# Partition-major node layout inside each 512-row group: DMA views, histogram indices, and the partial last group

A Trainium2 kernel in raw Bass, reviewed for correctness before it was run.

## The reference

~~~python
import numpy as np
import jax
import jax.numpy as jnp
def _softmax(x, axis=-1):
    return jax.nn.softmax(x, axis=axis)
def _gelu(x):
    return jax.nn.gelu(x, approximate=True)
def _silu(x):
    return jax.nn.silu(x)
def _sigmoid(x):
    return jax.nn.sigmoid(x)
def _layernorm(x, axis=-1, eps=1e-05):
    m = jnp.mean(x, axis=axis, keepdims=True)
    v = jnp.var(x, axis=axis, keepdims=True)
    return (x - m) / jnp.sqrt(v + eps)
def _scatter_add(tgt, idx, src, axis=0):
    return tgt.at[idx].add(src)
def _segment_sum(src, seg, n):
    return jax.ops.segment_sum(src, seg, n)
kernel_name = 'mk_gnn_preln_d4_gnn_r64_5a35c5'
def setup_inputs(seed: int=0):
    np.random.seed(seed)
    _w = jnp.asarray
    def _rec_inputs():
        import jax
        import jax.numpy as jnp
        _gk = jax.random.key(seed)
        x = -0.0002117 + 1 * jax.random.normal(jax.random.fold_in(_gk, 1), (10000, 512), jnp.float32)
        src = jax.random.randint(jax.random.fold_in(_gk, 2), (5000,), 0, 10000, jnp.int32)
        dst = jax.random.randint(jax.random.fold_in(_gk, 3), (5000,), 0, 10000, jnp.int32)
        _o = jnp.argsort(dst, stable=True)
        src = src[_o]
        dst = dst[_o]
        edge_attr_128 = 0.000276752 + 1.00001 * jax.random.normal(jax.random.fold_in(_gk, 11), (5000, 128), jnp.float32)
        edge_type_8 = jax.random.randint(jax.random.fold_in(_gk, 13), (5000,), 0, 8, jnp.int32)
        edge_weight = jax.random.uniform(jax.random.fold_in(_gk, 14), (5000,), jnp.float32, 0.0, 0.999999)
        return (x, src, dst, edge_attr_128, edge_type_8, edge_weight)
    x, src, dst, edge_attr_128, edge_type_8, edge_weight = _rec_inputs()
    def _L0_gnn_setup():
        import jax, jax.numpy as jnp
        import numpy as np
        N_NODES = 50000
        N_EDGES = 2000
        F_NODE = 512
        F_EDGE = 128
        IN_SZ = F_NODE + F_EDGE
        HID = IN_SZ * 2
        IN2 = F_NODE + HID
        def _glorot(key, shape):
            fan_in, fan_out = shape
            lim = (6.0 / (fan_in + fan_out)) ** 0.5
            return jax.random.uniform(key, shape, jnp.float32, -lim, lim)
        key = jax.random.key(seed)
        ks = jax.random.split(key, 12)
        x = jax.random.normal(ks[0], (N_NODES, F_NODE), jnp.float32)
        edge_index = jax.random.randint(ks[1], (2, N_EDGES), 0, N_NODES, jnp.int64)
        edge_attr = jax.random.normal(ks[2], (N_EDGES, F_EDGE), jnp.float32)
        W1 = _glorot(ks[3], (IN_SZ, HID))
        b1 = jnp.zeros((HID,), jnp.float32)
        W2 = _glorot(ks[4], (HID, HID))
        b2 = jnp.zeros((HID,), jnp.float32)
        W3 = _glorot(ks[5], (IN2, IN_SZ))
        b3 = jnp.zeros((IN_SZ,), jnp.float32)
        W4 = _glorot(ks[6], (IN_SZ, F_NODE))
        b4 = jnp.zeros((F_NODE,), jnp.float32)
        return {'x': x, 'edge_index': edge_index, 'edge_attr': edge_attr, 'W1': W1, 'b1': b1, 'W2': W2, 'b2': b2, 'W3': W3, 'b3': b3, 'W4': W4, 'b4': b4}
    _L0_gnn_all = _L0_gnn_setup()
    _L0_gnn_in = {k: v for k, v in _L0_gnn_all.items() if k in ('W1', 'b1', 'W2', 'b2', 'W3', 'b3', 'W4', 'b4')}
    del _L0_gnn_all
    def _L1_gnn_setup():
        import jax, jax.numpy as jnp
        import numpy as np
        N, IN_DIM, H, D, E = (50000, 512, 8, 64, 12500)
        NEG_SLOPE = 0.2
        LN_EPS = 1e-05
        key = jax.random.key(seed)
        ks = jax.random.split(key, 8)
        x = jax.random.normal(ks[0], (N, IN_DIM), dtype=jnp.float32)
        edge_index = jax.random.randint(ks[1], (2, E), 0, N, dtype=jnp.int64)
        edge_type = jax.random.randint(ks[2], (E,), 0, 8, dtype=jnp.int64)
        edge_weight = jax.random.uniform(ks[3], (E,), dtype=jnp.float32)
        W = jax.random.normal(ks[4], (H * D, IN_DIM), dtype=jnp.float32) * (1.0 / np.sqrt(IN_DIM))
        a_src = jax.random.normal(ks[5], (H, D), dtype=jnp.float32) * (1.0 / np.sqrt(D))
        a_dst = jax.random.normal(ks[6], (H, D), dtype=jnp.float32) * (1.0 / np.sqrt(D))
        et_emb = jax.random.normal(ks[7], (8, H), dtype=jnp.float32)
        ln_gamma = jnp.ones((H * D,), dtype=jnp.float32)
        ln_beta = jnp.zeros((H * D,), dtype=jnp.float32)
        return {'x': x, 'edge_index': edge_index, 'edge_type': edge_type, 'edge_weight': edge_weight, 'W': W, 'a_src': a_src, 'a_dst': a_dst, 'et_emb': et_emb, 'ln_gamma': ln_gamma, 'ln_beta': ln_beta}
    _L1_gnn_all = _L1_gnn_setup()
    _L1_gnn_in = {k: v for k, v in _L1_gnn_all.items() if k in ('W', 'a_src', 'a_dst', 'et_emb', 'ln_gamma', 'ln_beta')}
    del _L1_gnn_all
    def _L2_gnn_setup():
        import jax, jax.numpy as jnp
        import numpy as np
        N_NODES = 50000
        N_EDGES = 6250
        IN_DIM = 512
        OUT_DIM = 512
        key = jax.random.key(seed)
        k1, k2, k3, k4 = jax.random.split(key, 4)
        x = jax.random.normal(k1, (N_NODES, IN_DIM), dtype=jnp.float32)
        edge_index = jax.random.randint(k2, (2, N_EDGES), 0, N_NODES, dtype=jnp.int64)
        W = jax.random.normal(k3, (OUT_DIM, IN_DIM), dtype=jnp.float32) / np.sqrt(IN_DIM)
        b = jax.random.normal(k4, (OUT_DIM,), dtype=jnp.float32) * 0.01
        return {'x': x, 'edge_index': edge_index, 'W': W, 'b': b}
    _L2_gnn_all = _L2_gnn_setup()
    _L2_gnn_in = {k: v for k, v in _L2_gnn_all.items() if k in ('W', 'b')}
    del _L2_gnn_all
    def _L3_gnn_setup():
        import jax, jax.numpy as jnp
        import numpy as np
        N = 100000
        E = 12500
        IN_FEATS = 512
        N_HIDDEN = 128
        key = jax.random.key(seed)
        k1, k2, k3, k4, k5, k6 = jax.random.split(key, 6)
        inputs = jax.random.normal(k1, (N, IN_FEATS), dtype=jnp.float32)
        edge_index = jax.random.randint(k2, (2, E), 0, N, dtype=jnp.int64)
        edge_attr = jax.random.uniform(k3, (E,), dtype=jnp.float32)
        s_gcn = jnp.sqrt(6.0 / (IN_FEATS + N_HIDDEN)).astype(jnp.float32)
        W_gcn = jax.random.uniform(k4, (IN_FEATS, N_HIDDEN), dtype=jnp.float32, minval=-s_gcn, maxval=s_gcn)
        b_gcn = jnp.zeros((N_HIDDEN,), dtype=jnp.float32)
        s_fc = jnp.sqrt(6.0 / (N_HIDDEN + IN_FEATS)).astype(jnp.float32)
        W_fc = jax.random.uniform(k5, (IN_FEATS, N_HIDDEN), dtype=jnp.float32, minval=-s_fc, maxval=s_fc)
        b_fc = jax.random.uniform(k6, (IN_FEATS,), dtype=jnp.float32, minval=-1.0 / np.sqrt(N_HIDDEN), maxval=1.0 / np.sqrt(N_HIDDEN))
        return {'inputs': inputs, 'edge_index': edge_index, 'edge_attr': edge_attr, 'W_gcn': W_gcn, 'b_gcn': b_gcn, 'W_fc': W_fc, 'b_fc': b_fc}
    _L3_gnn_all = _L3_gnn_setup()
    _L3_gnn_in = {k: v for k, v in _L3_gnn_all.items() if k in ('W_gcn', 'b_gcn', 'W_fc', 'b_fc')}
    del _L3_gnn_all
    return {'x': x, 'src': src, 'dst': dst, 'edge_attr_128': edge_attr_128, 'edge_type_8': edge_type_8, 'edge_weight': edge_weight, 'L0_gnn_W1': _L0_gnn_in['W1'], 'L0_gnn_b1': _L0_gnn_in['b1'], 'L0_gnn_W2': _L0_gnn_in['W2'], 'L0_gnn_b2': _L0_gnn_in['b2'], 'L0_gnn_W3': _L0_gnn_in['W3'], 'L0_gnn_b3': _L0_gnn_in['b3'], 'L0_gnn_W4': _L0_gnn_in['W4'], 'L0_gnn_b4': _L0_gnn_in['b4'], 'L1_gnn_W': _L1_gnn_in['W'], 'L1_gnn_a_src': _L1_gnn_in['a_src'], 'L1_gnn_a_dst': _L1_gnn_in['a_dst'], 'L1_gnn_et_emb': _L1_gnn_in['et_emb'], 'L1_gnn_ln_gamma': _L1_gnn_in['ln_gamma'], 'L1_gnn_ln_beta': _L1_gnn_in['ln_beta'], 'L2_gnn_W': _L2_gnn_in['W'], 'L2_gnn_b': _L2_gnn_in['b'], 'L3_gnn_W_gcn': _L3_gnn_in['W_gcn'], 'L3_gnn_b_gcn': _L3_gnn_in['b_gcn'], 'L3_gnn_W_fc': _L3_gnn_in['W_fc'], 'L3_gnn_b_fc': _L3_gnn_in['b_fc']}
def reference(x, src, dst, edge_attr_128, edge_type_8, edge_weight, L0_gnn_W1, L0_gnn_b1, L0_gnn_W2, L0_gnn_b2, L0_gnn_W3, L0_gnn_b3, L0_gnn_W4, L0_gnn_b4, L1_gnn_W, L1_gnn_a_src, L1_gnn_a_dst, L1_gnn_et_emb, L1_gnn_ln_gamma, L1_gnn_ln_beta, L2_gnn_W, L2_gnn_b, L3_gnn_W_gcn, L3_gnn_b_gcn, L3_gnn_W_fc, L3_gnn_b_fc):
    import jax
    import jax.numpy as jnp
    def _L0_gnn_ref(x, edge_index, edge_attr, W1, b1, W2, b2, W3, b3, W4, b4):
        import jax, jax.numpy as jnp
        import numpy as np
        N_NODES = 50000
        N_EDGES = 2000
        F_NODE = 512
        F_EDGE = 128
        IN_SZ = F_NODE + F_EDGE
        HID = IN_SZ * 2
        IN2 = F_NODE + HID
        def _glorot(key, shape):
            fan_in, fan_out = shape
            lim = (6.0 / (fan_in + fan_out)) ** 0.5
            return jax.random.uniform(key, shape, jnp.float32, -lim, lim)
        row, col = (edge_index[0], edge_index[1])
        h = jnp.concatenate([x[row], edge_attr], axis=1)
        h = jax.nn.relu(h @ W1 + b1) @ W2 + b2
        n = x.shape[0]
        sums = jax.ops.segment_sum(h, col, num_segments=n)
        cnt = jax.ops.segment_sum(jnp.ones((h.shape[0],), h.dtype), col, num_segments=n)
        agg = sums / jnp.maximum(cnt, 1.0)[:, None]
        z = jnp.concatenate([x, agg], axis=1)
        return jax.nn.relu(z @ W3 + b3) @ W4 + b4
    def _L1_gnn_ref(x, edge_index, edge_type, edge_weight, W, a_src, a_dst, et_emb, ln_gamma, ln_beta):
        import jax, jax.numpy as jnp
        import numpy as np
        N, IN_DIM, H, D, E = (50000, 512, 8, 64, 12500)
        NEG_SLOPE = 0.2
        LN_EPS = 1e-05
        n, h_, d_ = (x.shape[0], a_src.shape[0], a_src.shape[1])
        h = (x @ W.T).reshape(n, h_, d_)
        src, dst = (edge_index[0], edge_index[1])
        h_src = h[src]
        e_src = jnp.einsum('ehd,hd->eh', h_src, a_src)
        e_dst = jnp.einsum('ehd,hd->eh', h[dst], a_dst)
        e = jax.nn.leaky_relu(e_src + e_dst, NEG_SLOPE)
        e = e * (1.0 + et_emb[edge_type])
        e = e * edge_weight[:, None]
        e_max = jnp.zeros((n, h_), x.dtype).at[dst].max(e)
        e = jnp.exp(e - e_max[dst])
        e_sum = jnp.zeros((n, h_), x.dtype).at[dst].add(e)
        alpha = e / (e_sum[dst] + 1e-10)
        msg = h_src * alpha[:, :, None]
        out = jnp.zeros((n, h_, d_), x.dtype).at[dst].add(msg).reshape(n, h_ * d_)
        out = out + x
        mu = jnp.mean(out, axis=-1, keepdims=True)
        var = jnp.var(out, axis=-1, keepdims=True)
        return (out - mu) / jnp.sqrt(var + LN_EPS) * ln_gamma + ln_beta
    def _L2_gnn_ref(x, edge_index, W, b):
        import jax, jax.numpy as jnp
        import numpy as np
        N_NODES = 50000
        N_EDGES = 6250
        IN_DIM = 512
        OUT_DIM = 512
        n = x.shape[0]
        loops = jnp.arange(n, dtype=edge_index.dtype)
        row = jnp.concatenate([edge_index[0], loops])
        col = jnp.concatenate([edge_index[1], loops])
        deg = jax.ops.segment_sum(jnp.ones(row.shape[0], dtype=x.dtype), row, num_segments=n)
        dis = jax.lax.rsqrt(deg)
        norm = dis[row] * dis[col]
        h = x @ W.T + b
        out = jax.ops.segment_sum(norm[:, None] * h[row], col, num_segments=n)
        return jax.nn.relu(out)
    def _L3_gnn_ref(inputs, edge_index, edge_attr, W_gcn, b_gcn, W_fc, b_fc):
        import jax, jax.numpy as jnp
        import numpy as np
        N = 100000
        E = 12500
        IN_FEATS = 512
        N_HIDDEN = 128
        x = inputs @ W_gcn
        src, dst = (edge_index[0], edge_index[1])
        msg = x[src] * edge_attr[:, None]
        h = jax.ops.segment_sum(msg, dst, num_segments=inputs.shape[0]) + b_gcn
        return h @ W_fc.T + b_fc
    edge_index = jnp.stack([src, dst])
    h = jnp.maximum(_layernorm(x, axis=-1), 0.0)
    x = x + _L0_gnn_ref(h, edge_index, edge_attr_128, L0_gnn_W1, L0_gnn_b1, L0_gnn_W2, L0_gnn_b2, L0_gnn_W3, L0_gnn_b3, L0_gnn_W4, L0_gnn_b4)
    h = jnp.maximum(_layernorm(x, axis=-1), 0.0)
    x = x + _L1_gnn_ref(h, edge_index, edge_type_8, edge_weight, L1_gnn_W, L1_gnn_a_src, L1_gnn_a_dst, L1_gnn_et_emb, L1_gnn_ln_gamma, L1_gnn_ln_beta)
    h = jnp.maximum(_layernorm(x, axis=-1), 0.0)
    x = x + _L2_gnn_ref(h, edge_index, L2_gnn_W, L2_gnn_b)
    h = jnp.maximum(_layernorm(x, axis=-1), 0.0)
    x = x + _L3_gnn_ref(h, edge_index, edge_weight, L3_gnn_W_gcn, L3_gnn_b_gcn, L3_gnn_W_fc, L3_gnn_b_fc)
    return x
_drawn_inputs = setup_inputs
def setup_inputs(seed=0):
    import zlib
    import numpy as np
    out = dict(_drawn_inputs(seed))
    spreads = {'L0_gnn_b1': (0.0, 0.292),
     'L0_gnn_b2': (0.0, 0.1),
     'L0_gnn_b3': (0.0, 0.1),
     'L0_gnn_b4': (0.0, 0.1),
     'L1_gnn_ln_gamma': (1.0, 0.2),
     'L1_gnn_ln_beta': (0.0, 0.1),
     'L3_gnn_b_gcn': (0.0, 0.1)}
    factors = {'L1_gnn_a_src': 3.888, 'L1_gnn_a_dst': 4.362, 'L1_gnn_et_emb': 3.053, 'L2_gnn_b': 8.0}
    for name, (base, spread) in spreads.items():
        noise = np.random.default_rng([zlib.crc32(name.encode()), seed]).standard_normal(out[name].shape)
        drawn = base * np.exp(spread * noise) if base else spread * noise
        out[name] = jnp.asarray(drawn.astype(out[name].dtype))
    for name, factor in factors.items():
        out[name] = (out[name] * factor).astype(out[name].dtype)
    return out
~~~

## The kernel before

This version passed the check below.

Parts that the change does not touch are left out, as marked.

~~~python
import concourse.bass as bass
from concourse import mybir
from contextlib import ExitStack
F32 = mybir.dt.float32
F32R = mybir.dt.float32r
I32 = mybir.dt.int32
U32 = mybir.dt.uint32
U16 = mybir.dt.uint16
ALU = mybir.AluOpType
ACT = mybir.ActivationFunctionType
P = 128
NODES = 10000
EDGES = 5000
F = 512
FE = 128
IN = F + FE
HID = 2 * IN
KF = F // P
KI = IN // P
KH = HID // P
HEADS = 8
HD = F // HEADS
GW = F // 2
HALF = IN // 2
GROUP = 4
NEW = P - 1
ET = 40
EG = ET // GROUP
ER = EG // 2
NT = 80
NG = NT // GROUP
NR = NG // 2
ROWS_E = ET * P
ROWS_N = NT * P
EPS = 1e-5
XW = F + 4
FAR = 1.0e6
assert ET * NEW >= EDGES and NT * P >= NODES and (ET - 1) * NEW < EDGES
def group_rows(table, g, cols):
    return table[bass.ds(g * (GROUP * P), GROUP * P), 0:cols].rearrange("(j p) f -> p j f", p=P)
def tiles(x, width=F):
    return [x[:, i // GROUP, i % GROUP, 0:width] for i in range(2 * GROUP)]
def over(ap, shape):
    return ap.broadcast_to(shape)
def layer_norm_stats(dve, rows, st, steps, base, var_ready):
    for i, row in enumerate(rows):
        dve.bn_stats(st["raw"][:, i, :], row).then_inc(steps, 1)
    dve.wait_ge(steps, base + len(rows))
    dve.sem_inc(st["go"], 1)
    for i in range(len(rows)):
        dve.bn_aggr(st["mv"][:, i, :], st["raw"][:, i, :]).then_inc(var_ready, 1)
def layer_norm_std(act, st, eps):
    return act.activation(st["std"][:, :], st["mv"][:, :, 1], ACT.Sqrt, bias=eps[:, 0:1])
def layer_norm_scale(dve, st, steps, base, norm_ready, times=None):
    dve.reciprocal(st["rstd"][:, :], st["std"][:, :]).then_inc(steps, 1)
    dve.wait_ge(steps, base)
    if times is not None:
        dve.tensor_tensor(st["rstd"][:, :], st["rstd"][:, :], times, ALU.mult).then_inc(steps, 1)
        dve.wait_ge(steps, base + 1)
    dve.scalar_tensor_tensor(out=st["shift"][:, :], in0=st["mv"][:, :, 0], scalar=-1.0, in1=st["rstd"][:, :],
                             op0=ALU.mult, op1=ALU.mult).then_inc(norm_ready, 1)
def relu_norm(act, out, x, st, i):
    return act.activation(out, x, ACT.Relu, bias=st["shift"][:, i:i + 1], scale=st["rstd"][:, i:i + 1])
class Core:
    def __init__(self, nc):
        self.nc = nc
        self.whole = ExitStack()
        self.sems = []
    def run(self, build, *args):
        self.sems = []
        build(self.nc, self, *args)
        self.nc.clear_and_free_semaphores(self.sems)
        self.nc.all_engine_barrier()
    def sem(self, name):
        self.sems.append(self.nc.alloc_semaphore(name))
        return self.sems[-1]
    def sb(self, stack, name, shape, dt=F32):
        return stack.enter_context(self.nc.sbuf_tensor(name, shape, dt))
    def ps(self, stack, name, shape):
        return stack.enter_context(self.nc.psum_tensor(name, shape, F32))
    def stats(self, stack, name):
        return {"go": self.sem(name + "_lngo"), "raw": self.sb(stack, name + "_raw", [P, 2 * GROUP, 6]),
                "mv": self.sb(stack, name + "_mv", [P, 2 * GROUP, 2]),
                "std": self.sb(stack, name + "_std", [P, 2 * GROUP]),
# ... lines 85 to 92 left out
def three(pe, out, a, b, first, last):
    (ah, al), (bh, bl) = a, b
    pe.matmul(out, ah, bh, start=first, stop=False)
    pe.matmul(out, ah, bl, start=False, stop=False)
    return pe.matmul(out, al, bh, start=False, stop=last)
def prepare(nc, core, a, keep, l0):
    sem = core.sem
    idx_loaded, small_loaded, w1_loaded, rows_loaded, packed = (sem("a_" + n) for n in ("idx", "small", "w1", "rows", "packed"))
    w3_loaded = [sem(f"a_w3p{q}") for q in range(5)]
    w2_loaded = [sem("a_w2l0"), sem("a_w2l1")]
    iota_ready, zero_ready, ident_ready, dve_step = sem("a_iota"), sem("a_zero"), sem("a_ident"), sem("a_dve")
    onehot_ready, hist_read, hist_done = sem("a_onehot"), sem("a_hist_read"), sem("a_hist")
    count_ready, root_ready = sem("a_count"), sem("a_root")
    w3_hi, w3_lo, w2_hi, w2_lo, w1_hi, w1_lo, b2_hi, b2_lo = (
        sem("a_" + n) for n in ("w3hi", "w3lo", "w2hi", "w2lo", "w1hi", "w1lo", "b2hi", "b2lo"))
    fold_ready, fold_hi, fold_lo, c2_ready = sem("a_fold"), sem("a_fold_hi"), sem("a_fold_lo"), sem("a_c2")
    assert EG == KH
    QR = ROWS_E // 4
    with ExitStack() as st:
        sb = lambda n, s, d=F32: core.sb(st, "a_" + n, s, d)
        dst_i, nxt_i, src_i, typ_i = (sb(n, [P, ET], I32) for n in ("dst", "nxt", "src", "typ"))
        wgt = sb("wgt", [P, ET])
        emb = sb("emb", [P, HEADS * HEADS])
        hl = sb("hl", [P, 4, ET], I32)
        last = sb("last", [P, ET])
        val = sb("val", [P, ET])
        iota_i = sb("iotai", [P, P], I32)
        iota_f = sb("iotaf", [P, P])
        slot_i = sb("sloti", [P, ET], I32)
        pick = sb("pick", [P, ET])
        term = sb("term", [P, ET, HEADS])
        onehot = sb("onehot", [P, 4, GROUP, P])
        zeros = sb("zeros", [P, P])
        found = sb("found", [P, NT])
        root = sb("root", [P, NT])
        rows32 = sb("rows32", [P, QR], I32)
        raw = sb("raw", [P, KI * HID])
        W2m = sb("W2m", [P, 2, KH, P])
        W2h, W2l = sb("W2h", [P, 2, KH, P], F32R), sb("W2l", [P, 2, KH, P], F32R)
        b2c = sb("b2c", [P, KH])
# ... lines 133 to 147 left out
        with nc.Block() as block:
# ... lines 149 to 217 left out
            def _(dve):
                n = 0
                def step(ins):
                    nonlocal n
                    n += 1
                    ins.then_inc(dve_step, 1)
                    dve.wait_ge(dve_step, n)
                def spread(q):
                    dve.wait_ge(rows_loaded, 16 * (q + 1))
                    dve.tensor_copy(keep["rows"][:, q * QR:(q + 1) * QR], rows32[:, :]).then_inc(packed, 1)
                step(dve.memset(keep["eps"][:, :], EPS))
                dve.wait_ge(iota_ready, 2)
                dve.wait_ge(idx_loaded, 16 * 6)
                step(dve.tensor_copy(iota_f[:, :], iota_i[:, :]))
                for k, ids in enumerate((src_i, dst_i)):
                    step(dve.tensor_scalar(hl[:, 2 * k, :], ids[:, :], 127, None, ALU.bitwise_and))
                    step(dve.tensor_scalar(hl[:, 2 * k + 1, :], ids[:, :], 7, None, ALU.logical_shift_right))
                step(dve.tensor_tensor(last[:, :], dst_i[:, :], nxt_i[:, :], ALU.not_equal))
                step(dve.tensor_tensor(val[:, :], last[:, :], slot_i[:, :], ALU.mult))
                spread(0)
                dve.wait_ge(b2_hi, 1)
                dve.tensor_tensor(b2l[:, :, :], over(b2c[:, :].unsqueeze(2), [P, KH, P]), b2h[:, :, :].bitcast(F32),
                                  ALU.subtract).then_inc(b2_lo, 1)
                spread(1)
                def split(it, b):
                    dve.wait_ge(w2_hi, it * 2 + (b + 1))
                    dve.tensor_tensor(W2l[:, b, :, :], W2m[:, b, :, :], W2h[:, b, :, :].bitcast(F32), ALU.subtract).then_inc(w2_lo, 1)
                split(0, 0)
                for q in range(5):
                    dve.wait_ge(w3_hi, q + 1)
                    dve.tensor_tensor(W3l[:, 2 * q:2 * q + 2, :], W3raw[:, 2 * q:2 * q + 2, :],
                                      W3h[:, 2 * q:2 * q + 2, :].bitcast(F32), ALU.subtract).then_inc(w3_lo, 1)
                    if q in (1, 3):
                        spread(q // 2 + 2)
                def body(it, b, more):
# ... lines 253 to 256 left out
                    for q, (part, width) in enumerate(((0, P), (1, NT), (2, P), (3, NT))):
                        cols = over(hl[:, part, bass.ds(g * GROUP, GROUP)].unsqueeze(2), [P, GROUP, width])
                        dve.tensor_tensor(onehot[:, q, :, 0:width], over(iota_f[:, 0:width].unsqueeze(1), [P, GROUP, width]),
                                          cols, ALU.is_equal).then_inc(onehot_ready, 1)
                    dve.wait_ge(onehot_ready, g * 5 + 4)
                    dve.tensor_tensor(onehot[:, 3, :, 0:NT], onehot[:, 3, :, 0:NT],
# ... lines 263 to 270 left out
                def factors(types):
                    if 0 in types:
                        step(dve.memset(fac, 1.0))
                    for k in types:
                        step(dve.tensor_scalar(pick[:, :], typ_i[:, :], float(k), None, ALU.is_equal))
                        step(dve.tensor_tensor(term[:, :, :], over(pick[:, :].unsqueeze(2), [P, ET, HEADS]),
                                               over(emb[:, k * HEADS:(k + 1) * HEADS].unsqueeze(1), [P, ET, HEADS]), ALU.mult))
                        step(dve.tensor_tensor(fac, fac, term[:, :, :], ALU.add))
                    if HEADS - 1 in types:
                        step(dve.tensor_tensor(fac, fac, over(wgt[:, :].unsqueeze(2), [P, ET, HEADS]), ALU.mult))
# ... lines 281 to 288 left out
                dve.wait_ge(hist_done, 1)
                dve.tensor_scalar(found[:, :], hist[:, 0, 0:NT], 1.0, None, ALU.add).then_inc(count_ready, 1)
                dve.wait_ge(root_ready, 1)
                step(dve.reciprocal(keep["dis"][:, 0:NT], root[:, :]))
# ... lines 293 to 346 left out
def layer0_edges(nc, core, a, keep, l0, T0):
# ... lines 348 to 361 left out
    with ExitStack() as st:
        sb = lambda n, s, d=F32: core.sb(st, "b_" + n, s, d)
        X = sb("X", [P, 2, GROUP, F])
# ... lines 365 to 368 left out
        R = sb("R", [P, GROUP * P])
# ... lines 370 to 375 left out
        T = sb("T", [P, IN])
# ... lines 377 to 381 left out
        SW = (HALF, HALF + 2)
        with nc.Block() as block:
            @block.gpsimd
            def _(pool):
                with pool.Fori(0, ER + 1) as r:
# ... lines 387 to 390 left out
                    for i in range(2 * GROUP):
                        pool.indirect_dma_start(X[:, i // GROUP, i % GROUP, :], None, a["x"][:, :],
                                                bass.IndirectOffsetOnAxis(idx[:, i:i + 1], 0),
                                                bounds_check=NODES - 1, oob_is_err=False).then_inc(x_loaded[i // GROUP], 16)
                    pool.wait_ge(x_loaded[0], r * 64 + 64)
                    pool.wait_ge(x_loaded[1], r * 64 + 64)
# ... lines 397 to 480 left out
            def _(dve):
                dve.memset(ones[:, :], 1.0).then_inc(dve_init, 1)
                dve.wait_ge(dve_init, 1)
                dve.tensor_copy(Yh[:, :, IN:IN + 2], over(ones[:, :].unsqueeze(1), [P, 2, 2])).then_inc(dve_init, 1)
                dve.tensor_scalar(Yl[:, :, IN:IN + 2], over(ones[:, :].unsqueeze(1), [P, 2, 2]), 0.0, None, ALU.mult).then_inc(dve_init, 1)
                dve.memset(carry[:, :], 0.0).then_inc(dve_init, 1)
                def norm(r):
# ... lines 488 to 613 left out
Z_SLOT = ((0, 1), (2, 3), (4,), ())
def layer0_nodes(nc, core, a, keep, T0, x1):
# ... lines 616 to 626 left out
    TPR = 2 * (KF + KI)
    GT = 2 * GROUP
    with ExitStack() as st:
        sb = lambda n, s, d=F32: core.sb(st, "c_" + n, s, d)
        X = sb("X", [P, 2, GROUP, F])
        XB = sb("XB", [P, 2, GROUP, F])
        G = sb("G", [P, 2, GROUP, IN])
        idx = sb("idx", [P, GT], I32)
        stt = core.stats(st, "c")
        hTh, hTl = sb("hTh", [P, 2, KF, GROUP * P], F32R), sb("hTl", [P, 2, KF, GROUP * P], F32R)
        U = sb("U", [P, 2, GROUP, IN])
        R = sb("R", [P, 2, GROUP * P])
        zh, zl = sb("zh", [P, 2, KI, GROUP * P], F32R), sb("zl", [P, 2, KI, GROUP * P], F32R)
        W3h, W3l = sb("W3h", [P, KF, IN], F32R), sb("W3l", [P, KF, IN], F32R)
        W4h, W4l = sb("W4h", [P, KI, F], F32R), sb("W4l", [P, KI, F], F32R)
        b3, b4 = sb("b3", [P, KI]), sb("b4", [P, F])
        tp = core.ps(st, "c_tp_ps", [P, 2, 512])
        u = core.ps(st, "c_u_ps", [P, 4, 512])
        o = core.ps(st, "c_o_ps", [P, 2, 512])
        W3raw = U[:, 0, :, :]
        W4raw = U[:, 1, :, :].rearrange("p j n -> p (j n)").rearrange("p (k n) -> p k n", k=KI)
        with nc.Block() as block:
            @block.sync
            def _(sp):
                def load(g, b):
                    sp.dma_start(X[:, b, :, :], group_rows(a["x"], g, F)).then_inc(x_loaded[b], 16)
                def load_last(buf, b, sems):
                    at = (NG - 1) * GROUP * P
                    left = NODES - at
                    for j in range((left + P - 1) // P):
                        n = min(P, left - j * P)
                        sp.dma_start(buf[0:n, b, j, :], a["x"][at + j * P:at + j * P + n, :]).then_inc(sems[b], 16)
                def residual(g, b):
                    sp.dma_start(XB[:, b, :, :], group_rows(a["x"], g, F)).then_inc(res_loaded[b], 16)
                def store(r, g, b):
                    sp.wait_ge(o_out, r * GT + (4 * b + 4 + 2))
                    sp.dma_start(group_rows(x1, g, F), XB[:, b, :, :]).then_inc(stored[b], 16)
                for b in range(2):
                    load(b, b)
                sp.dma_start(W3raw, a["L0_gnn_W3"][0:F, :].rearrange("(k p) n -> p k n", p=P)).then_inc(w3_loaded, 16)
                sp.dma_start(W4raw, a["L0_gnn_W4"].rearrange("(k p) n -> p k n", p=P)).then_inc(w_loaded, 16)
                sp.dma_start(b3[:, :], a["L0_gnn_b3"].rearrange("(k p) -> p k", p=P),
                             allow_slow_non_contiguous=True).then_inc(w_loaded, 16)
                sp.dma_start(b4[:, :], a["L0_gnn_b4"].rearrange("(o n) -> o n", o=1).broadcast_to([P, F])).then_inc(w_loaded, 16)
                sp.wait_ge(init, 2)
                with sp.Fori(0, NR - 2) as r:
                    sp.wait_ge(tp_ready, r * TPR + 2 * KF)
                    for b in range(2):
# ... lines 675 to 678 left out
                    for b in range(2):
                        store(r, r * 2 + b, b)
                for r in (NR - 2, NR - 1):
                    sp.wait_ge(tp_ready, r * TPR + 2 * KF)
                    for b in range(2):
                        if r == NR - 1:
                            load(b, b)
                        elif b:
                            load_last(X, b, x_loaded)
                        else:
                            load(2 * r + 2, b)
                    for b in range(2):
                        sp.wait_ge(stored[b], 16 * r)
                        if r == NR - 1 and b:
                            load_last(XB, b, res_loaded)
                        else:
                            residual(2 * r + b, b)
                    for b in range(2):
                        store(r, 2 * r + b, b)
                for b in range(2):
                    sp.wait_ge(stored[b], 16 * NR)
                    sp.wait_ge(x_loaded[b], 16 * (NR + 1) + 32 * b)
            @block.gpsimd
            def _(pool):
                pool.memset(G[:, :, :, :], 0.0).then_inc(init, 1)
                pool.memset(XB[:, 1, :, :], 0.0).then_inc(init, 1)
                pool.wait_ge(w_loaded, 48)
                pool.wait_ge(init, 2)
                def round_(r, late):
                    pool.tensor_copy(idx[:, :], keep["slot"][:, bass.ds(r * GT, GT)]).then_inc(idx_staged, 1)
                    pool.wait_ge(idx_staged, r + 1)
                    pool.wait_ge(u_out, r * (2 * GT) + 4)
                    pool.sem_inc(go, 1)
                    for i in range(GT):
                        pool.indirect_dma_start(G[:, i // GROUP, i % GROUP, :], None, T0[:, :],
                                                bass.IndirectOffsetOnAxis(idx[:, i:i + 1], 0),
                                                bounds_check=ROWS_E - 1, oob_is_err=False).then_inc(run_loaded[i // GROUP], 16)
                    for b in range(2):
                        pool.wait_ge(res_loaded[b], r * 16 + (16 + late * b))
                        pool.tensor_tensor(XB[:, b, :, :], XB[:, b, :, :], over(b4[:, :].unsqueeze(1), [P, GROUP, F]),
                                           ALU.add).then_inc(res_ready, 1)
                    for b in range(2):
                        pool.wait_ge(run_loaded[b], r * 64 + 64)
                    pool.sem_inc(go, 1)
                with pool.Fori(0, NR - 1) as r:
                    round_(r, 0)
                round_(NR - 1, 32)
            @block.scalar
            def _(act):
                def root(r):
                    act.wait_ge(var_ready, r * GT + GT)
                    layer_norm_std(act, stt, keep["eps"]).then_inc(std_ready, 1)
                    act.wait_ge(norm_ready, r + 1)
                def norm_rows(first):
                    for i in (first, first + 1):
                        x = X[:, i // GROUP, i % GROUP, :]
                        relu_norm(act, x, x, stt, i).then_inc(h_ready, 1)
                def turned_rows(r, chunks):
                    for k in chunks:
                        act.wait_ge(tp_ready, r * TPR + (k + 1))
                        act.copy(hTh[:, k // KF, k % KF, :], tp[:, k % 2, :]).then_inc(hT_hi, 1)
                def hidden(r, b, chunks):
# ... lines 741 to 751 left out
                split_on_act(act, W4raw, W4h[:, :, :], w_loaded, 48, w_hi)
                with act.Fori(0, NR) as r:
                    for j in range(GROUP):
                        hidden(r, 0, Z_SLOT[j])
# ... lines 756 to 763 left out
            def _(dve):
# ... lines 765 to 788 left out
                def add_run(r, b, j):
# ... lines 790 to 793 left out
                    for h in range(2):
                        w = slice(h * HALF, (h + 1) * HALF)
                        dve.scalar_tensor_tensor(out=U[:, b, j, w], in0=G[:, b, j, w],
                                                 scalar=keep["has"][:, bass.ds(r * GT + t, 1)],
                                                 in1=u[:, 2 * (t % 2) + h, 0:HALF], op0=ALU.mult, op1=ALU.add
                                                 ).then_inc(u_out, 1)
                def add_residual(r, b, j):
# ... lines 801 to 803 left out
                    dve.wait_ge(o_ready, r * GT + (t + 1))
                    dve.tensor_tensor(XB[:, b, j, :], o[:, t % 2, :], XB[:, b, j, :], ALU.add).then_inc(o_out, 1)
                def round_(r, late):
                    for j in range(GROUP):
                        add_run(r, 0, j)
# ... lines 809 to 814 left out
                            scale(r + 1)
                        add_residual(r, 0, j)
                        hidden(r, 1, Z_SLOT[j])
                    for j in range(GROUP):
                        add_residual(r, 1, j)
                        turned_rows(r + 1, (2 * j, 2 * j + 1))
                for i in range(GROUP):
                    stats(0, 0, 2 * i)
                scale(0)
                split_on_dve(dve, W3raw, W3h[:, :, :], W3l[:, :, :], w_hi, 1, w_lo)
                turned_rows(0, range(2 * KF))
                split_on_dve(dve, W4raw, W4h[:, :, :], W4l[:, :, :], w_hi, 2, w_lo)
                with dve.Fori(0, NR - 2) as r:
                    round_(r, 0)
                for r in (NR - 2, NR - 1):
                    round_(r, 32)
            @block.tensor
            def _(pe):
                def transpose(r, k, source):
                    pe.wait_ge(tp_free, r * TPR + (k + 1))
                    for j in range(GROUP):
                        mm = pe.transpose(tp[:, k % 2, j * P:(j + 1) * P], source(j), keep["ident"][:, :])
                    mm.then_inc(tp_ready, 1)
                def turn_rows(r, chunks):
                    for k in chunks:
                        b, c = k // KF, k % KF
                        if c == 0:
                            pe.wait_ge(h_ready, r * GT + (GROUP * b + GROUP))
                        transpose(r, k, lambda j: X[:, b, j, c * P:(c + 1) * P])
                def turn_sums(r, b, chunks):
                    for c in chunks:
# ... lines 846 to 873 left out
                pe.wait_ge(w_lo, 1)
                with pe.Fori(0, NR) as r:
                    for j in range(GROUP):
                        first(r, 0, j)
# ... lines 878 to 886 left out
def layer1_messages(nc, core, a, keep, x1, msg, logit):
# ... lines 888 to 897 left out
    MW = (F + HEADS) // 2
    with ExitStack() as st:
        sb = lambda n, s, d=F32: core.sb(st, "d_" + n, s, d)
        X = sb("X", [P, 2, 2, GROUP, F])
# ... lines 902 to 1124 left out
def layer1_softmax(nc, core, a, keep, logit):
# ... lines 1126 to 1128 left out
    with ExitStack() as st:
        sb = lambda n, s, d=F32: core.sb(st, "s_" + n, s, d)
        L = sb("L", [HEADS, ROWS_E])
# ... lines 1132 to 1137 left out
        with nc.Block() as block:
            @block.sync
            def _(sp):
                sp.dma_start(ids[:, :], a["dst_flat"].broadcast_to([HEADS, ROWS_E])).then_inc(loaded, 16)
            @block.tensor
            def _(pe):
# ... lines 1144 to 1161 left out
            def _(dve):
                dve.memset(same[:, 0:1], 0).then_inc(same_ready, 1)
                dve.memset(same[:, ROWS_E:ROWS_E + 1], 0).then_inc(same_ready, 1)
                dve.wait_ge(loaded, 16)
                dve.tensor_tensor(same[:, 1:ROWS_E], ids[:, 1:ROWS_E], ids[:, 0:ROWS_E - 1], ALU.is_equal).then_inc(same_ready, 1)
                dve.wait_ge(same_ready, 3)
                dve.wait_ge(flat, EG)
# ... lines 1169 to 1175 left out
def layer1_sums(nc, core, a, keep, msg, prob, T1):
# ... lines 1177 to 1181 left out
    LW = (GW, GW + HEADS)
    with ExitStack() as st:
        sb = lambda n, s, d=F32: core.sb(st, "e_" + n, s, d)
        Y = sb("Y", [P, GROUP, 1, F + HEADS])
# ... lines 1186 to 1189 left out
        T = sb("T", [P, GROUP, F])
        s = core.ps(st, "e_s_ps", [P, 2 * GROUP, 512])
        half = HEADS // 2
        with nc.Block() as block:
# ... lines 1194 to 1234 left out
            def _(dve):
# ... lines 1236 to 1241 left out
                def sums(g, j):
                    t = g * GROUP + j
                    dve.wait_ge(carry_ready, t * 2 + 3)
                    dve.tensor_scalar(den[:, :], s[:, 2 * j + 1, GW:GW + HEADS], 1e-10, None, ALU.add).then_inc(den_step, 1)
                    dve.wait_ge(den_step, t * 2 + 1)
                    dve.reciprocal(inv[:, :], den[:, :]).then_inc(den_step, 1)
# ... lines 1248 to 1297 left out
def layer1_nodes(nc, core, a, keep, x1, T1, x2):
# ... lines 1299 to 1306 left out
    GT = 2 * GROUP
    with ExitStack() as st:
        sb = lambda n, s, d=F32: core.sb(st, "n_" + n, s, d)
        X = sb("X", [P, 2, 2, GROUP, F])
        G = sb("G", [P, 2, 2, GROUP, F])
        H = sb("H", [P, 2, GROUP, F])
        O = sb("O", [P, 2, GROUP, XW])
# ... lines 1314 to 1324 left out
        with nc.Block() as block:
            @block.sync
            def _(sp):
# ... lines 1328 to 1340 left out
                rounds(sp, body)
                sp.wait_ge(stored, 16 * NG)
            @block.gpsimd
            def _(pool):
# ... lines 1345 to 1358 left out
                def body(q, rb, one_more, two_more):
# ... lines 1360 to 1362 left out
                    for b in range(2):
                        pool.tensor_tensor(X[:, rb, b, :, :], X[:, rb, b, :, :], over(beta[:, :].unsqueeze(1), [P, GROUP, F]),
                                           ALU.add).then_inc(res_ready, 1)
                    if one_more:
                        pool.wait_ge(out_ready, r * GT)
# ... lines 1368 to 1395 left out
            def _(dve):
# ... lines 1397 to 1412 left out
                def body(q, rb, one_more, two_more):
# ... lines 1414 to 1442 left out
                    for i in range(GT + 1):
# ... lines 1444 to 1448 left out
                        if i:
# ... lines 1450 to 1452 left out
                            dve.tensor_tensor(O[:, (i - 1) // GROUP, (i - 1) % GROUP, 0:F], sums[i - 1],
                                              X[:, rb, (i - 1) // GROUP, (i - 1) % GROUP, :], ALU.add).then_inc(out_ready, 1)
                stats1(0, 0, range(GT))
                mean1(0, 0)
                scale1(0, 0)
                rounds(dve, body)
def layer2_edges(nc, core, a, keep, x2, T2):
# ... lines 1460 to 1467 left out
    GT = 2 * GROUP
    W = XW
    HW = W // 2
    with ExitStack() as st:
        sb = lambda n, s, d=F32: core.sb(st, "f_" + n, s, d)
        X = sb("X", [P, ET, XW])
# ... lines 1474 to 1477 left out
        T = sb("T", [P, GROUP, W])
# ... lines 1479 to 1481 left out
        with nc.Block() as block:
# ... lines 1483 to 1500 left out
            def _(act):
# ... lines 1502 to 1507 left out
                def split(r, i):
# ... lines 1509 to 1511 left out
                    act.copy(Yh[:, i % GROUP, :], tile(r, i, W)).then_inc(y_hi, 1)
                def round_(r, last):
                    for i in range(GT):
                        for h in range(2):
# ... lines 1516 to 1533 left out
            def _(dve):
# ... lines 1535 to 1537 left out
                def scale(r):
                    ends = X[:, bass.ds(r * GT, GT), F:XW]
                    own = X[0:1, bass.ds(r * GT, GT), F:XW]
                    dve.tensor_scalar(own, own, 0.0, None, ALU.mult).then_inc(masked, 1)
                    dve.wait_ge(ln_step, r * 10 + GT)
                    dve.sem_inc(stt["go"], 1)
# ... lines 1544 to 1552 left out
                def split(r, i):
                    dve.wait_ge(y_hi, r * GT + (i + 1))
                    dve.tensor_tensor(Yl[:, i % GROUP, :], tile(r, i, W), Yh[:, i % GROUP, :].bitcast(F32),
                                      ALU.subtract).then_inc(y_lo, 1)
                def round_(r, last, loaded):
                    for i in range(GT):
                        j = i % GROUP
# ... lines 1560 to 1610 left out
def layer2_nodes(nc, core, a, keep, x2, T2, x3):
# ... lines 1612 to 1614 left out
    RING = 4
# ... lines 1616 to 1621 left out
    TW = F + 2
    with ExitStack() as st:
        sb = lambda n, s, d=F32: core.sb(st, "g_" + n, s, d)
        X = sb("X", [P, RING, GROUP, XW])
        G = sb("G", [P, 2, GROUP, TW])
        H = sb("H", [P, 2, GROUP, F])
        V = sb("V", [P, GROUP, F])
        O = sb("O", [P, 2, GROUP, F])
# ... lines 1630 to 1644 left out
        def there(it, u, ahead):
            return not isinstance(it, int) or it * RING + u + ahead < NG
        def cols(u):
            return slice(GROUP * (u % 2), GROUP * (u % 2) + GROUP)
        with nc.Block() as block:
            @block.sync
            def _(sp):
# ... lines 1652 to 1666 left out
                for b in range(2):
                    sp.wait_ge(stored[b], 16 * NR)
            @block.gpsimd
            def _(pool):
# ... lines 1671 to 1685 left out
                def body(it, u):
                    if there(it, u, 3):
                        gather(*((it, 3) if u == 0 else (it + 1, u - 1)))
                    for j in range(GROUP):
# ... lines 1690 to 1692 left out
                        pool.sem_inc(go, 1)
                        pool.tensor_tensor(O[:, u % 2, j, :], V[:, j, :], X[:, u, j, 0:F], ALU.add).then_inc(out_ready, 1)
                for u in range(3):
                    gather(0, u)
# ... lines 1697 to 1748 left out
            def _(dve):
# ... lines 1750 to 1767 left out
                def norms(it, u):
# ... lines 1769 to 1772 left out
                    dve.wait_ge(ns_step, it * 8 + (2 * u + 1))
                    dve.tensor_tensor(ns[:, u, :], ns[:, u, :], keep["dis2"][:, bass.ds(g * GROUP, GROUP)], ALU.add).then_inc(ns_step, 1)
                def add_runs(it, u, rows):
                    for j in rows:
                        h = H[:, u % 2, j, :]
                        dve.wait_ge(h_ready, it * 16 + (4 * u + j + 1))
                        dve.scalar_tensor_tensor(out=h, in0=G[:, u % 2, j, 0:F],
                                                 scalar=keep["dish"][:, bass.ds((it * RING + u) * GROUP + j, 1)], in1=h,
                                                 op0=ALU.mult, op1=ALU.add).then_inc(a_ready, 1)
                def turned(it, u, c):
                    dve.wait_ge(hT_hi, it * 16 + (4 * u + c + 1))
                    dve.tensor_tensor(hTl[:, u % 2, c, :], tp[:, c % 2, :], hTh[:, u % 2, c, :].bitcast(F32),
                                      ALU.subtract).then_inc(tp_free, 1)
                def add_bias(it, u, j):
# ... lines 1787 to 1790 left out
                    dve.scalar_tensor_tensor(out=V[:, j, :], in0=bias[:, :], scalar=ns[:, u, j:j + 1],
                                             in1=o[:, j, :], op0=ALU.mult, op1=ALU.add).then_inc(biased, 1)
                def body(it, u):
                    nxt = (it, u + 1) if u < 3 else (it + 1, 0)
# ... lines 1795 to 1856 left out
def layer3_edges(nc, core, a, keep, x3, T3):
# ... lines 1858 to 1867 left out
    D = FE
    GP = GROUP * P
    with ExitStack() as st:
        sb = lambda n, s, d=F32: core.sb(st, "h_" + n, s, d)
        X = sb("X", [P, ET, F])
        H = sb("H", [P, 2, GROUP, F])
# ... lines 1874 to 1879 left out
        M = sb("M", [P, GP])
        Y = sb("Y", [P, GROUP, D])
# ... lines 1882 to 1884 left out
        Z = sb("Z", [P, GROUP, F])
# ... lines 1886 to 1899 left out
        with nc.Block() as block:
# ... lines 1901 to 1977 left out
            def _(dve):
# ... lines 1979 to 2005 left out
                def out(g, j):
                    dve.wait_ge(z_ready, g * GROUP + (j + 1))
                    dve.wait_ge(stored[j], g * 16)
                    dve.tensor_tensor(Z[:, j, :], z[:, j % 2, :], const[:, :], ALU.add).then_inc(z_out, 1)
                def body(g, b, turn, norm):
                    if turn:
# ... lines 2012 to 2044 left out
                dve.wait_ge(const_ready, 1)
                dve.tensor_tensor(const[:, :], z[:, 0, :], bf[:, :], ALU.add).then_inc(const_out, 1)
                weigh(0)
                dve.wait_ge(const_out, 1)
# ... lines 2049 to 2106 left out
def layer3_nodes(nc, core, a, keep, x3, T3, out):
# ... lines 2108 to 2112 left out
    with ExitStack() as st:
        sb = lambda n, s, d=F32: core.sb(st, "i_" + n, s, d)
        X = sb("X", [P, 2, GROUP, F])
        G = sb("G", [P, 2, GROUP, F])
        idx = sb("idx", [P, 2, GROUP], I32)
        Wf, bf, const = sb("Wf", [P, F]), sb("bf", [P, F]), sb("const", [P, F])
        bg, bgw = sb("bg", [P, 1]), sb("bgw", [P, P])
        z = core.ps(st, "i_z_ps", [P, 512])
        with nc.Block() as block:
            @block.sync
            def _(sp):
                sp.dma_start(Wf[:, :], a["WfT"]).then_inc(w_loaded, 16)
                sp.dma_start(bg[:, :], a["L3_gnn_b_gcn"].rearrange("(p o) -> p o", o=1)).then_inc(w_loaded, 16)
                sp.dma_start(bf[:, :], a["L3_gnn_b_fc"].rearrange("(o n) -> o n", o=1).broadcast_to([P, F])).then_inc(w_loaded, 16)
                with sp.Fori(0, NR) as r:
                    for b in range(2):
                        sp.wait_ge(stored[b], r * 16)
                        sp.dma_start(X[:, b, :, :], group_rows(x3, r * 2 + b, F)).then_inc(x_loaded[b], 16)
            @block.gpsimd
            def _(pool):
                with pool.Fori(0, NR) as r:
                    for b in range(2):
                        g = r * 2 + b
# ... lines 2136 to 2141 left out
                        for i in range(GROUP):
                            pool.indirect_dma_start(G[:, b, i, :], None, T3[:, :], bass.IndirectOffsetOnAxis(idx[:, b, i:i + 1], 0),
                                                    bounds_check=ROWS_E - 1, oob_is_err=False).then_inc(run_loaded[b], 16)
            @block.scalar
            def _(act):
                def fill(b):
                    act.copy(G[:, b, :, :], over(const[:, :].unsqueeze(1), [P, GROUP, F])).then_inc(filled, 1)
                act.wait_ge(const_out, 1)
                fill(0)
                fill(1)
                with act.Fori(0, NR - 1) as r:
                    for b in range(2):
                        act.wait_ge(out_ready, r * 2 + (b + 1))
                        act.dma_start(group_rows(out, r * 2 + b, F), X[:, b, :, :]).then_inc(stored[b], 16)
                        fill(b)
                act.wait_ge(out_ready, NG - 1)
                act.dma_start(group_rows(out, NG - 2, F), X[:, 0, :, :]).then_inc(stored[0], 16)
                act.wait_ge(out_ready, NG)
                at = (NG - 1) * GROUP * P
                for j in range((NODES - at + P - 1) // P):
                    n = min(P, NODES - at - j * P)
                    act.dma_start(out[at + j * P:at + j * P + n, :], X[0:n, 1, j, :]).then_inc(stored[1], 16)
                act.wait_ge(stored[0], 16 * NR)
                act.wait_ge(stored[1], 16 * (NR - 1) + 48)
            @block.vector
            def _(dve):
                dve.wait_ge(w_loaded, 48)
                dve.tensor_copy(bgw[:, :], over(bg[:, 0:1], [P, P])).then_inc(wide, 1)
                dve.wait_ge(const_ready, 1)
                dve.tensor_tensor(const[:, :], z[:, :], bf[:, :], ALU.add).then_inc(const_out, 1)
                with dve.Fori(0, NR) as r:
                    for b in range(2):
                        dve.wait_ge(x_loaded[b], r * 16 + 16)
                        dve.wait_ge(run_loaded[b], r * 64 + 64)
                        dve.tensor_tensor(X[:, b, :, :], X[:, b, :, :], G[:, b, :, :], ALU.add).then_inc(out_ready, 1)
            @block.tensor
            def _(pe):
                pe.wait_ge(wide, 1)
                pe.matmul(z[:, :], bgw[:, :], Wf[:, :], start=True, stop=True).then_inc(const_ready, 1)
def program(nc, a, out, stop_after=9):
    core = Core(nc)
    with core.whole:
        outer = core.whole
        keep = {
            "src": core.sb(outer, "src", [P, ET + 2 * GROUP], I32), "dst": core.sb(outer, "dstk", [P, ET + 2 * GROUP], I32),
            "rows": core.sb(outer, "rows", [P, ROWS_E + GROUP * P], U16), "fac": core.sb(outer, "fac", [P, ET, HEADS]),
            "wgt": core.sb(outer, "wgt", [P, ET]), "ident": core.sb(outer, "ident", [P, P]), "eps": core.sb(outer, "eps", [P, 1]),
            "slot": core.sb(outer, "slot", [P, NT + 8], I32),
        }
        for n in ("dis", "dis2", "has", "dish"):
            keep[n] = core.sb(outer, n, [P, NT + 8])
        def table(name, rows, width, last):
            return out if last == stop_after else nc.dram_tensor(name, (rows, width), F32).ap()
        T0 = table("T0", ROWS_E, IN, 1)
        x1 = table("x1", ROWS_N, F, 2)
        T1 = table("T1", ROWS_E, F, 3)
        x2 = table("x2", ROWS_N, XW, 4)
        T2 = table("T2", ROWS_E, F + 2, 5)
        x3 = table("x3", ROWS_N, F, 6)
        T3 = table("T3", ROWS_E, F, 7)
        with ExitStack() as w:
            l0 = {"W1h": core.sb(w, "W1h", [P, KI, HID], F32R), "W1l": core.sb(w, "W1l", [P, KI, HID], F32R),
# ... lines 2204 to 2263 left out
def kernel(**inputs):
# ... lines 2265 to 2270 left out
    args = {n: nc.dram_tensor("in_" + n, v.shape, _mybir.dt.from_np(v.dtype), kind="ExternalInput").ap()
            for n, v in arrays.items()}
    out = nc.dram_tensor("out_0", (NODES, F), _mybir.dt.float32, kind="ExternalOutput").ap()
# ... lines 2274 to 2277 left out
~~~

## The change

Each group of 512 node rows is now spread so that partition p holds the four consecutive rows 4p to 4p+3, instead of every 128th row. A group load or store then moves one contiguous run per partition, four rows long. The node histogram in `prepare` splits ids by the same rule, so degrees and run slots land in the matching partition and tile. The partial last group becomes two DMAs over partition ranges instead of three over row tiles, and the waits that counted three are lowered to two.

~~~diff
--- before.py
+++ after.py
@@ -34,11 +34,13 @@
 ROWS_N = NT * P
 EPS = 1e-5
 XW = F + 4
 FAR = 1.0e6
+LAST = ((0, 64), (64, 4))
+assert (NG - 1) * GROUP * P + sum(n for _, n in LAST) * GROUP == NODES and len(LAST) == 2
 assert ET * NEW >= EDGES and NT * P >= NODES and (ET - 1) * NEW < EDGES
 def group_rows(table, g, cols):
-    return table[bass.ds(g * (GROUP * P), GROUP * P), 0:cols].rearrange("(j p) f -> p j f", p=P)
+    return table[bass.ds(g * (GROUP * P), GROUP * P), 0:cols].rearrange("(p j) f -> p j f", p=P)
 def tiles(x, width=F):
     return [x[:, i // GROUP, i % GROUP, 0:width] for i in range(2 * GROUP)]
 def over(ap, shape):
     return ap.broadcast_to(shape)
@@ -113,8 +115,9 @@
         dst_i, nxt_i, src_i, typ_i = (sb(n, [P, ET], I32) for n in ("dst", "nxt", "src", "typ"))
         wgt = sb("wgt", [P, ET])
         emb = sb("emb", [P, HEADS * HEADS])
         hl = sb("hl", [P, 4, ET], I32)
+        within = sb("within", [P, ET], I32)
         last = sb("last", [P, ET])
         val = sb("val", [P, ET])
         iota_i = sb("iotai", [P, P], I32)
         iota_f = sb("iotaf", [P, P])
@@ -229,10 +232,12 @@
                 dve.wait_ge(iota_ready, 2)
                 dve.wait_ge(idx_loaded, 16 * 6)
                 step(dve.tensor_copy(iota_f[:, :], iota_i[:, :]))
                 for k, ids in enumerate((src_i, dst_i)):
-                    step(dve.tensor_scalar(hl[:, 2 * k, :], ids[:, :], 127, None, ALU.bitwise_and))
-                    step(dve.tensor_scalar(hl[:, 2 * k + 1, :], ids[:, :], 7, None, ALU.logical_shift_right))
+                    step(dve.tensor_scalar(hl[:, 2 * k, :], ids[:, :], 2, 127, ALU.logical_shift_right, ALU.bitwise_and))
+                    step(dve.tensor_scalar(within[:, :], ids[:, :], GROUP - 1, None, ALU.bitwise_and))
+                    step(dve.tensor_scalar(hl[:, 2 * k + 1, :], ids[:, :], 9, 2, ALU.logical_shift_right, ALU.logical_shift_left))
+                    step(dve.tensor_tensor(hl[:, 2 * k + 1, :], hl[:, 2 * k + 1, :], within[:, :], ALU.add))
                 step(dve.tensor_tensor(last[:, :], dst_i[:, :], nxt_i[:, :], ALU.not_equal))
                 step(dve.tensor_tensor(val[:, :], last[:, :], slot_i[:, :], ALU.mult))
                 spread(0)
                 dve.wait_ge(b2_hi, 1)
@@ -650,13 +655,12 @@
             def _(sp):
                 def load(g, b):
                     sp.dma_start(X[:, b, :, :], group_rows(a["x"], g, F)).then_inc(x_loaded[b], 16)
                 def load_last(buf, b, sems):
-                    at = (NG - 1) * GROUP * P
-                    left = NODES - at
-                    for j in range((left + P - 1) // P):
-                        n = min(P, left - j * P)
-                        sp.dma_start(buf[0:n, b, j, :], a["x"][at + j * P:at + j * P + n, :]).then_inc(sems[b], 16)
+                    for p, n in LAST:
+                        at = (NG - 1) * GROUP * P + p * GROUP
+                        sp.dma_start(buf[p:p + n, b, :, :], a["x"][at:at + n * GROUP, :].rearrange("(p j) f -> p j f", p=n)
+                                     ).then_inc(sems[b], 16)
                 def residual(g, b):
                     sp.dma_start(XB[:, b, :, :], group_rows(a["x"], g, F)).then_inc(res_loaded[b], 16)
                 def store(r, g, b):
                     sp.wait_ge(o_out, r * GT + (4 * b + 4 + 2))
@@ -696,9 +700,9 @@
                     for b in range(2):
                         store(r, 2 * r + b, b)
                 for b in range(2):
                     sp.wait_ge(stored[b], 16 * NR)
-                    sp.wait_ge(x_loaded[b], 16 * (NR + 1) + 32 * b)
+                    sp.wait_ge(x_loaded[b], 16 * (NR + 1) + 16 * b)
             @block.gpsimd
             def _(pool):
                 pool.memset(G[:, :, :, :], 0.0).then_inc(init, 1)
                 pool.memset(XB[:, 1, :, :], 0.0).then_inc(init, 1)
@@ -721,9 +725,9 @@
                         pool.wait_ge(run_loaded[b], r * 64 + 64)
                     pool.sem_inc(go, 1)
                 with pool.Fori(0, NR - 1) as r:
                     round_(r, 0)
-                round_(NR - 1, 32)
+                round_(NR - 1, 16)
             @block.scalar
             def _(act):
                 def root(r):
                     act.wait_ge(var_ready, r * GT + GT)
@@ -826,9 +830,9 @@
                 split_on_dve(dve, W4raw, W4h[:, :, :], W4l[:, :, :], w_hi, 2, w_lo)
                 with dve.Fori(0, NR - 2) as r:
                     round_(r, 0)
                 for r in (NR - 2, NR - 1):
-                    round_(r, 32)
+                    round_(r, 16)
             @block.tensor
             def _(pe):
                 def transpose(r, k, source):
                     pe.wait_ge(tp_free, r * TPR + (k + 1))
@@ -2156,14 +2160,13 @@
                         fill(b)
                 act.wait_ge(out_ready, NG - 1)
                 act.dma_start(group_rows(out, NG - 2, F), X[:, 0, :, :]).then_inc(stored[0], 16)
                 act.wait_ge(out_ready, NG)
-                at = (NG - 1) * GROUP * P
-                for j in range((NODES - at + P - 1) // P):
-                    n = min(P, NODES - at - j * P)
-                    act.dma_start(out[at + j * P:at + j * P + n, :], X[0:n, 1, j, :]).then_inc(stored[1], 16)
+                for p, n in LAST:
+                    at = (NG - 1) * GROUP * P + p * GROUP
+                    act.dma_start(out[at:at + n * GROUP, :].rearrange("(p j) f -> p j f", p=n), X[p:p + n, 1, :, :]).then_inc(stored[1], 16)
                 act.wait_ge(stored[0], 16 * NR)
-                act.wait_ge(stored[1], 16 * (NR - 1) + 48)
+                act.wait_ge(stored[1], 16 * (NR - 1) + 32)
             @block.vector
             def _(dve):
                 dve.wait_ge(w_loaded, 48)
                 dve.tensor_copy(bgw[:, :], over(bg[:, 0:1], [P, P])).then_inc(wide, 1)
~~~

## The check

The check is the build for the chip, then a run in the instruction-level simulator with its race detector on. The run must end, and the outputs must be finite and agree with the reference within bounds. The ways it can end:

A. it passes
B. a data race: two accesses to the same memory (SBUF, PSUM or DRAM) that nothing orders, a PSUM bank conflict among them
C. a semaphore race: a wait that different increments can meet, or an increment or clear that is not ordered with a wait and can change what the wait sees
D. deadlock or hang: instructions wait on each other for ever, whether the build finds the cycle, the simulator stops, or the run times out
E. NaN or inf turns up in an output or on the way
F. wrong values: finite, but they differ from the reference by more than the check allows
G. a read of memory that was never written or still holds another tile's data, or an access out of bounds
H. the build refuses the kernel: no space, an operand or instruction that the hardware rules do not allow, or a check of the builder such as low-precision accumulation
I. the chip stops the program with an error

## The review, before the run

**Index map (highest risk).** The new view `"(p j) f -> p j f"` puts row n of group g = n>>9 at partition (n>>2)&127 and tile 4g+(n&3).
- `hl[:, 2*k]` is (ids>>2)&127.
- `hl[:, 2*k+1]` is ((ids>>9)<<2) plus `within` = ids&3.
- Id 9999 gives high part 19·4+3 = 79, below NT = 80, and low part 2499&127 = 67. In the view, row 9999−9728 = 271 is partition 67, j = 3, so the two agree.
- A pad id of 10000 to 10239 lands on its own padded row. An id of 10240 or more gives a high part of at least 80 and matches no one-hot column, as before.
- `slot`, `has`, `dis`, `dis2` and `dish` derive from this histogram, so they follow the layout.

**New VectorE instructions.** Both two-op `tensor_scalar` calls pair bitwise operations with bitwise operations on int32. The add is a separate `tensor_tensor`. The Trainium skill's VectorE page says integers pass through fp32 and are exact below 2^24, which covers every valid id. Every instruction goes through `step`, so reuse of `within` across the two k trips is ordered. `dve_step` rises by four more, but `n` is counted in the same closure. The visible cross-engine events use their own semaphores.

**Last group.** `LAST` covers 64·4 + 4·4 = 272 rows, and 9728 + 272 = 10000. The two pieces use disjoint partitions 0–63 and 64–67, and both DRAM slices stay in bounds.

**`x_loaded` in `layer0_nodes`.**
- b = 0: 1 initial load, 8 in the loop, 1 and 1 after it, which is 11·16 = 16·(NR+1).
- b = 1: 9·16 + 32 + 16 = 192, which equals `16 * (NR + 1) + 16 * b`.
- After `load_last` the total is 176. Round NR−2 prepares round NR−1 and needs 160 + 16 = 176. The following dummy load brings 192. `round_(r, 16)` fits, provided the hidden `stats` applies `late * b` as the pool code does.

**`res_loaded`.** b = 1 gets 9·16 + 32 = 176. Pool waits for 9·16 + 16 + 16 = 176. The b = 0 wait is unaffected.

**`stored` in `layer3_nodes`.** `stored[1]` gets 9·16 + 32, matching `16 * (NR - 1) + 32`. `stored[0]` stays at 160. Each of these waits asks for the full total of the DMAs sharing the semaphore, so partial completions cannot satisfy it early.

**Stale rows.** In the last group, partitions 68–127 of `X[:, 1]` hold finite, already normalised rows from an earlier round. `XB[:, 1]` was zeroed and then loaded. Node rows do not mix, and the padded rows of x1 are still written, so later full-group loads see initialised memory. `out` receives only partitions 0–67.

**Reuse in flight.** Loads still wait on `tp_ready`, residual loads on `stored[b]`, and output stores on `out_ready`. None of this ordering changed.

**DMA and space.** Partition stays the outer dimension on the SBUF side. `within` adds 160 bytes per partition. `prepare` holds large weight buffers and its full allocation is not visible, so space is a small residual risk.

**Least trusted place: uses of `group_rows` in elided code.**
- `slot_i` is unchanged, so the run tables T0 to T3 must keep row = 128·tile + partition. If `layer1_sums` or `layer2_edges` stored its `T` of shape `[P, GROUP, ...]` through `group_rows`, the gathers would fetch wrong rows and the values would be wrong.
- `layer0_edges` has a one-tile `T`, and `layer3_edges` waits on `stored[j]` per tile. That suggests per-tile stores with `GROUP` as a ring, though it does not prove it for T1 and T2.
- `msg` is safe if its writer and reader both use the helper.
- x1, x2 and x3 stay in row order in DRAM, so gathers by node id are unaffected as long as the node phases use the helper throughout.

Every visible count and index closes. The remaining doubt is a hidden caller.

Chances: A 0.73, B 0.03, C 0.02, D 0.03, E 0.01, F 0.12, G 0.02, H 0.03, I 0.01.

Forecast: A.

## The result

The version passed the check. It also gave the right result on a Trainium2 chip.

## Which parts matter

Each of these was run through the same check:

- the change without its part at lines 233 to 658 (from `step(dve.tensor_scalar(hl[:, 2 * k, :], ids[:, :], 127, None, ALU.bitw`) of the kernel before: failed with a semaphore race ("SemaphoreRace: DVE (I-3712) waits for semaphore $106 c_x1 >= 176, which can be met by SP (I-3116) (incremented it to 160), SP (I-3117) (incremented it to 176) and also by SP (I-3117) (incremented it to 176), SP (I-3118) (incremented it to 192): on hardware the wait may pass after either.")
- the change without its part at lines 700 to 700 (from `sp.wait_ge(x_loaded[b], 16 * (NR + 1) + 32 * b)`) of the kernel before: deadlocked ("DeadlockException: Deadlock detected! / simulate(): machine quiescent with 5 timeline(s) still parked — deadlock: /   core 0 I-4474: parked on SemWait { wait: SyncWait { sync_type: semaphore, id: 106, ant_name: Some("c_x1"), wait_mode: sem_ge_imm, wait_value: Some(208), wait_reg: None }, receive_overhead_ns: 0 }")
- the change without its part at lines 830 to 2165 (from `round_(r, 32)`) of the kernel before: deadlocked ("DeadlockException: Deadlock detected! / simulate(): machine quiescent with 13 timeline(s) still parked — deadlock: /   core 0 I-3131: parked on SemWait { wait: SyncWait { sync_type: semaphore, id: 126, ant_name: Some("c_oout"), wait_mode: sem_ge_imm, wait_value: Some(70), wait_reg: None }, receive_overhead_ns: 0 }")

## Why

**The last-group counts.** NR is 10, and `x_loaded[1]` is the tightest.
- The first `load(b, b)` and eight loop trips bring it to 144.
- `load_last` at r = 8 adds two DMAs of 16, giving 176. The load at r = 9 gives 192, which is what `sp.wait_ge(x_loaded[b], 16 * (NR + 1) + 16 * b)` asks for.
- With `round_(r, 16)`, the VectorE wait before round 9 is 9·16 + 16 + 16 = 176, the full total at that point. The body of `stats` is not printed, but the tool names a DVE wait on `c_x1 >= 176`.
- The r = 9 load cannot fill that count early. SyncE first waits on `tp_ready, r * TPR + 2 * KF`, and those transposes need the normalised last group.

Three runs decide how exact this must be.
- **Without lines 233 to 658:** the old `load_last` issues three DMAs, so the semaphore passes 160, 176 and 192 while VectorE still waits for 176. The tool reported a semaphore race because different increments can meet that wait.
- **Without line 700:** SyncE asks for 208 and the sum stops at 192. The run deadlocked with `wait_value: Some(208)` on `c_x1`.
- **Without lines 830 to 2165:** VectorE keeps `round_(r, 32)` and by count wants 192 for the last group. In SyncE's code, `load_last` at r = 8 comes first, then `store(8, 16, 0)`, and only then the r = 9 load that would bring 192. That store waits on `o_out` for 8·8 + 6 = 70, and the tool shows a wait of 70 on `c_oout`. VectorE makes those residual additions in `round_(8, ...)`, so the fitting reading is that SyncE waits for VectorE, and VectorE for a load behind SyncE's own wait. VectorE's parked instruction is not printed.

Two more sums close by the same counting.
- `res_loaded[1]` gets 9·16 + 32 = 176, and GpSimd waits for 9·16 + (16 + 16). Leaving 32 there would ask for 192, which never comes (not run alone).
- `stored[1]` in `layer3_nodes` gets 9·16 + 32, matching `16 * (NR - 1) + 32`.

**The index map.** `group_rows` now puts row n at partition (n>>2)&127 and tile 4·(n>>9) + (n&3). The two shift lines, `within` and the final add compute exactly this. Id 9999 gives tile 79 and partition 67, matching the last row of `LAST`. The bitwise steps pair only with bitwise steps. The Trainium skill's VectorE page calls integers exact below 2^24, so the add is exact. Each write to `within` goes through `step`, which waits before the next instruction. The old split kept beside the new view would attach degrees and run slots to other nodes. By reading that gives wrong values, but the run that restored it stopped first at the semaphore race, so this was not run alone.

**The pieces and their rows.** 64·4 + 4·4 = 272 rows from 9728 end at 10000. Partitions 0–63 and 64–67 are disjoint. Rows of `X[:, 1]` beyond partition 67 hold older finite data, and `out` receives none of them. The old row-tile store kept in `layer3_nodes` would misplace the last rows. The new store was left out only together with the VectorE count, so the old store's own effect was not run.

**What stays open.** The edge tables T0 to T3 must keep the row numbering of the unchanged `slot_i`, which the review takes as 128·tile + partition. Neither the filling of `slot_i` nor the tables' stores are printed. The pass shows they agree with the gathers on the checked inputs. No run isolates them, the view itself or the histogram.

## On a chip

The result states that this version also gave the right result on a Trainium2 chip, so this pass is backed by a chip run. No timing is shown, so whether longer contiguous runs make it faster is open. The DMA page warns that two DMAs in flight on one semaphore make intermediate counts meaningless, and by the code, and by the tool's 176 for the VectorE wait, the waits after the paired last-group DMAs ask for the full sum.

## The review in hindsight

The review was right. The deciding step was the per-trip sum on `x_loaded`: "After `load_last` the total is 176. Round NR−2 prepares round NR−1 and needs 160 + 16 = 176. The following dummy load brings 192." The runs print the same 176 as the VectorE wait, 192 as the third increment of the old `load_last`, and 208 as the unreachable old final wait.

It also marked honestly that this held "provided the hidden `stats` applies `late * b` as the pool code does", and the tool's 176 bears that out.

The index map was checked with a boundary id against both the view and the one-hot width, which is a useful test for a layout change. The doubt it kept, a hidden caller of `group_rows` on an edge table, could not be closed from the printed lines. It gave that 0.12 for wrong values without letting it outweigh the counts that closed. No real flaw shows.

## What to carry to other kernels

When a change alters how many DMAs feed one semaphore, recount every wait on it, in every engine and at the final drain: in the runs, a wait left too high deadlocked and one set too low for the number of DMAs was a semaphore race. A wait that is too high can also stall on a later load of the same engine queue, so find that load in the issuing engine's code and check which waits stand before it. The DMA page says that only the full 16 of a DMA means all its data has landed, and that when two DMAs in flight share a semaphore, a wait for less than their sum can pass before the first has landed.
